# A change to a kernel

A Trainium2 kernel in raw Bass. Each change is traced through the code before it is run; then its result is given, and at the end why.

## The inputs

From the reference program:

~~~python
kernel_name = 'mk_lm_tower_d1_tok_ids512_r4_b3e938'
~~~

The reference program's inputs, by name, type and shape:

~~~text
x: int32 [32, 96]
L0_tok_emb: float32 [8000, 128]
L0_tok_Wq: float32 [128, 128]
L0_tok_bq: float32 [128]
L0_tok_Wk: float32 [128, 128]
L0_tok_bk: float32 [128]
L0_tok_Wv: float32 [128, 128]
L0_tok_bv: float32 [128]
L0_tok_attn_scale: float32 [128]
L0_tok_Wo: float32 [128, 128]
L0_tok_bo: float32 [128]
L0_tok_g1: float32 [128]
L0_tok_beta1: float32 [128]
L0_tok_W1: float32 [128, 512]
L0_tok_bf1: float32 [512]
L0_tok_W2: float32 [512, 128]
L0_tok_bf2: float32 [128]
L0_tok_g2: float32 [128]
L0_tok_beta2: float32 [128]
L0_attn_Wq: float32 [1024, 128]
L0_attn_Wk: float32 [1024, 128]
L0_attn_Wv: float32 [1024, 128]
L0_attn_Wo: float32 [128, 1024]
L0_ffn_ln1_g: float32 [128]
L0_ffn_ln1_b: float32 [128]
L0_ffn_Wr: float32 [128, 64]
L0_ffn_codebook: float32 [64, 64]
L0_ffn_W1: float32 [64, 128, 512]
L0_ffn_b1: float32 [64, 512]
L0_ffn_W2: float32 [64, 512, 128]
L0_ffn_b2: float32 [64, 128]
L0_ffn_Ws1: float32 [128, 256]
L0_ffn_bs1: float32 [256]
L0_ffn_Ws2: float32 [256, 128]
L0_ffn_bs2: float32 [128]
L0_ffn_ffln_g: float32 [128]
L0_ffn_ffln_b: float32 [128]
L0_ffn_Wf1: float32 [128, 512]
L0_ffn_bf1: float32 [512]
L0_ffn_Wf2: float32 [512, 128]
L0_ffn_bf2: float32 [128]
~~~

## The kernel

This version passes the check below. Parts that the changes do not touch are left out, as marked.

~~~python
from contextlib import ExitStack
import concourse.bass as bass
import numpy as np
from concourse import mybir
F32 = mybir.dt.float32
I32 = mybir.dt.int32
U32 = mybir.dt.uint32
ACT = mybir.ActivationFunctionType
ALU = mybir.AluOpType
AX = mybir.AxisListType
B, N, D = 32, 96, 128
G = 2
PAIRS = B // G
TN = G * N
T = B * N
VOCAB, DFF, H = 8000, 512, 8
FC = DFF // D
E, DR, TOPK, DSH = 64, 64, 2, 256
SC2 = DSH // D
TILE = 128
SLOTS = 16
ROWS_AHEAD = 8
BLOCK = 8
FIXED = 52
LEAST = 3
MOST = -(-((T * TOPK - E) // TILE + E - FIXED) // BLOCK)
MAXT = FIXED + MOST * BLOCK
SURE = FIXED + LEAST * BLOCK
RESULTS_AHEAD = 3
RESULT_SEMS = 4
TABN = E * T
QG = 4
SPLIT = 2
QM = N // (QG * SPLIT)
CQ = 3
CPB = QM // CQ
CH = G * CPB
CW = SPLIT * QG * CQ * N
TRING = 4
DEPTH = 5
VC = D + 2
EPS_TOK, EPS = 1e-6, 1e-5
SCALE = 1.0 / float(D) ** 0.5
TEMP = 0.7
SHARED = 0.25
MASKED = 1.0e30
DVE_LINKS = 14
WCOLS = 2 * DFF + FC + D
ROWS = ["bo", "g2", "beta2", "bs2", "fbf2"]
def known(value):
    return isinstance(value, int)
def wait(eng, sem, value, most=None):
    if known(value):
        if most is not None:
            value = min(value, most)
        if value <= 0:
            return
    eng.wait_ge(sem, value)
def in_turns(eng, body, loop=None):
    first, past = DEPTH, PAIRS - 1
    for n in range(-1, first):
        body(n)
    if loop is not None:
        loop.enter(first)
    with eng.Fori(first, past) as n:
        if loop is not None:
            loop.at(n)
        body(n)
    if loop is not None:
        loop.leave(past)
    for n in range(past, PAIRS + DEPTH):
        body(n)
def at(n, k, stage, *which):
    p = n - k
    if not known(p) or 0 <= p < PAIRS:
        stage(p, *which)
def program(nc, io, out):
    with ExitStack() as ctx:
        def sb(name, shape, dt=F32):
            return ctx.enter_context(nc.sbuf_tensor(name, shape, dt))
        def ps(name):
            return ctx.enter_context(nc.psum_tensor(name, [128, 512], F32))
        tok_dram = nc.dram_tensor("tok_dram", (TOPK * T, D), F32).ap()
        tab_dram = nc.dram_tensor("tab_dram", (TABN, 1), I32).ap()
        eo_dram = nc.dram_tensor("eo_dram", (MAXT * TILE, D), F32).ap()
        ident = sb("ident", [128, 128])
        tri = sb("tri", [N, N])
        ones = sb("ones", [N, 128])
        mask = sb("mask", [N, N])
        pe_rows = sb("pe_rows", [N, D])
        iota_e = sb("iota_e", [128, E])
        iota_t = sb("iota_t", [128, 1])
        row = {n: sb("row_" + n, [N, D]) for n in ROWS}
        b1f2 = sb("b1f2", [D, 1])
        x1bT = sb("x1bT", [D, TN])
        wqk = sb("wqk", [D, 2, D])
        wvT = sb("wvT", [D, D])
        wo = sb("wo", [D, D])
        wvo = sb("wvo", [D, D])
        bv_all = sb("bv_all", [D, N])
        v_bias = sb("v_bias", [N, D])
        w1 = sb("w1", [D, DFF])
        w2 = sb("w2", [D, FC, D])
        arena = sb("arena", [128, SLOTS * WCOLS])
        wslot = arena[:, :].rearrange("p (s c) -> p s c", s=SLOTS)
        raw = arena[:, TRING * CW:TRING * CW + 4 * H * D].rearrange("p (a n) -> p a n", a=4)
        mh = sb("mh", [D, H * D])
        vo = sb("vo", [D, H * D])
        wr = sb("wr", [D, DR])
        cbT = sb("cbT", [DR, E])
        ws1 = sb("ws1", [D, DSH])
        ws2 = sb("ws2", [D, SC2, D])
        wf1 = sb("wf1", [D, DFF])
        wf2 = sb("wf2", [D, FC, D])
        cols = sb("cols", [D, 11 + FC + SC2 + FC])
        bq, bk, ascale = cols[:, 0:1], cols[:, 1:2], cols[:, 2:3]
        ln1_g, ln1_b, ffln_g, ffln_b = (cols[:, i:i + 1] for i in range(3, 7))
        bv, g1, beta1, bf2 = (cols[:, i:i + 1] for i in range(7, 11))
        bf1 = cols[:, 11:11 + FC]
        bs1 = cols[:, 11 + FC:11 + FC + SC2]
        fbf1 = cols[:, 11 + FC + SC2:]
        apad = sb("apad", [D, 64])
        neghalf = sb("neghalf", [N, 2 * G])
        bs2q = sb("bs2q", [N, D])
        tok_i = sb("tok_i", [N, B], I32)
        tok_f = sb("tok_f", [N, B])
        neg_f = sb("neg_f", [N, B])
        eidx = sb("eidx", [N, B], I32)
        choice = sb("choice", [N, B * TOPK], I32)
        res = sb("res", [N, PAIRS, G, D])
        hall = sb("hall", [D, PAIRS, TN])
        gaps = sb("gaps", [N, PAIRS * G])
        gap_e = sb("gap_e", [N, PAIRS * G])
        wts = sb("wts", [N, PAIRS, G * TOPK])
        tid_now = sb("tid_now", [N, G * TOPK], I32)
        slot_now = sb("slot_now", [N, G * TOPK], I32)
        hm = sb("hm", [N, G, D])
        xs = sb("xs", [N, G, D])
        xT = sb("xT", [D, TN])
        qT = sb("qT", [D, TN])
        bqk = sb("bqk", [D, 1])
        vrow = sb("vrow", [N, G, VC])
        nmax = sb("nmax", [128, SPLIT])
        rsum = sb("rsum", [N, G])
        p1 = sb("p1", [128, SPLIT, N])
        p1T = sb("p1T", [N, G, N])
        x1 = sb("x1", [N, G, D])
        x1h = sb("x1h", [N, G, D])
        x1T = sb("x1T", [D, TN])
        hid = sb("hid", [D, FC, TN])
        xg = sb("xg", [N, G, D])
        h0 = sb("h0", [N, G, D])
        xa = sb("xa", [N, G, D])
        xaT = sb("xaT", [D, TN])
        gT = sb("gT", [D, H, TN])
        gT_cols = gT[:, :, :].rearrange("p h n -> p (h n)")
        eo = [gT_cols[:, r * D:(r + 1) * D] for r in range(ROWS_AHEAD)]
        vv_all = sb("vv", [128, G * H * D])
        vv = vv_all[0:N, :].rearrange("p (g d) -> p g d", g=G)
        pr_all = sb("pr", [128, G * H, N])
        pr = pr_all[0:N, :, :]
        sentinel = pr_all[:, :, :].rearrange("p a n -> p (a n)").bitcast(I32)
        prT_all = sb("prT", [128, G * H * N])
        prT = prT_all[0:N, :].rearrange("p (a n) -> p a n", n=N)
        hrow = [prT_all[:, r * D:(r + 1) * D] for r in range(ROWS_AHEAD)]
        mx2 = sb("mx2", [N, G * H])
        es2 = sb("es2", [N, G * H])
        rs2 = sb("rs2", [N, G * H])
        h1n = sb("h1n", [N, G, D])
        tn = sb("tn", [N, G, D])
        rT = sb("rT", [DR, TN])
        top = sb("top", [N, G, 8])
        topi = sb("topi", [N, G, 8], U32)
        topf = sb("topf", [N, PAIRS * G * TOPK])
        oh = sb("oh", [N, G, TOPK, E])
        ohs = sb("ohs", [N, G, E])
        cums = sb("cums", [N, G, E])
        cum = cums[:, 0, :]
        rjunk = sb("rjunk", [N, G * TOPK, E])
        rank = sb("rank", [N, G * TOPK])
        slotf = sb("slotf", [N, PAIRS * G * TOPK])
        first = sb("first", [N, G * TOPK])
        places = sb("places", [N, PAIRS * G * TOPK], I32)
        base = sb("base", [MAXT, E])
        stat = {n: sb("stat_" + n, [N, G, 6]) for n in ("x1", "x2", "h0", "h1")}
        mv = {n: sb("mv_" + n, [N, G, 2]) for n in ("x1", "x2", "h0", "h1")}
        rstd = {n: sb("rstd_" + n, [N, G]) for n in ("x1", "x2", "h0")}
        ve = {n: sb("ve_" + n, [N, G]) for n in ("x1", "x2", "h0")}
        ve_h = sb("ve_h", [N, 2 * G])
        rstd_h = sb("rstd_h", [N, 2 * G])
        cntf = sb("cntf", [MAXT, E])
        cnti = sb("cnti", [MAXT, E], I32)
        ntf = sb("ntf", [MAXT, E])
        tend = sb("tend", [MAXT, E])
        le = sb("le", [MAXT, E])
        lejunk = sb("lejunk", [MAXT, E])
        tcol = sb("tcol", [MAXT, 8])
        ui = sb("ui", [MAXT, 1], I32)
        tinfo = sb("tinfo", [MAXT, 4])
        ttab = sb("ttab", [1, MAXT + 2], I32)
        trow = sb("trow", [MAXT, 1], I32)
        idrows = vv_all[0:MAXT, 0:TILE].bitcast(I32)
        idf = vv_all[0:MAXT, TILE:2 * TILE]
        iall = vv_all[:, 2 * TILE:2 * TILE + MAXT].bitcast(I32)
        igather = sb("igather", [TILE, BLOCK], I32)
        hbT = sb("hbT", [D, 2, TILE])
        act_h = sb("act_h", [D, 2, DFF])
        zeros = act_h[:, :, :].rearrange("p a n -> p (a n)")
        ring = [arena[:, i * CW:(i + 1) * CW] for i in range(TRING)]
        er = arena[0:N, 0:PAIRS * G * TOPK * D].rearrange("p (a j d) -> p a j d", a=PAIRS, j=G * TOPK)
        sh = sb("sh", [D, SC2, TN])
        of = sb("of", [N, G, D])
        hm1, hm2, rh, rh2, fn, fT, fh = x1, xs, x1h, xg, xa, xT, hid
        fstat, fmv, fve, frstd = stat["x1"], mv["x1"], ve["x1"], rstd["x1"]
        b_s, b_qk, b_o, b_t, b_y = ps("b_s"), ps("b_qk"), ps("b_o"), ps("b_t"), ps("b_y")
        big = [ps("big0"), ps("big1"), ps("big2")]
        p_score = b_s[:, 0:SPLIT * N].rearrange("p (s n) -> p s n", s=SPLIT)
        p_k = b_qk[:, TN:2 * TN]
        p_vp = b_y[0:N, 0:G * D].rearrange("p (g n) -> p g n", g=G)
        p_rT = b_y[0:DR, 0:TN]
        p_lg = b_y[0:N, 288:288 + G * E].rearrange("p (g e) -> p g e", g=G)
        p_att = b_y[0:N, 0:G * VC].rearrange("p (g n) -> p g n", g=G)
        p_y = b_y[0:N, 0:G * D].rearrange("p (g n) -> p g n", g=G)
        p_ranks = b_y[0:N, 320:320 + G * E]
        p_rank = p_ranks.rearrange("p (g n) -> p g n", g=G)
        p_o = b_o[0:N, 0:G * D].rearrange("p (g n) -> p g n", g=G)
        s = {n: ctx.enter_context(nc.semaphore("s_" + n)) for n in [
            "ids", "ld_a", "ld_b", "late", "consts", "gate", "pool_c", "tab_init", "setup_mm", "setup",
            "raw_mm", "raw_ev", "emb0", "emb1", "emb2", "xs", "kept", "xs_t", "xT", "qk", "qk_ev", "add", "tanh", "score",
            "nmax", "exp1", "p1t", "p1T", "vp", "vp_ev", "att", "x1", "x1h", "x1_t", "x1T", "x1bT", "f", "f_ev", "y2",
            "x2", "h0_rows", "xa", "xa_t", "xaT", "hg", "hg_ev", "hv", "hv_ev", "s2", "s2_ev", "exp2", "rs2", "pn",
            "t2", "t2_ev", "o_init", "o", "h1n", "res", "tn", "tn_t", "hT", "r", "rT", "lg", "routed", "gap",
            "oh", "rank_ps", "rank", "slot", "tid", "scat", "tn_st", "gap_e", "wts", "chain",
            *[f"{m}_{n}" for m in ("var", "rstd") for n in ("x1", "x2", "h0", "h1")],
            "cnt", "tinfo", "trow", "ttab", "idrows", "idf", "ids_t", "iall", "cg", "zeros", "cleared", "places",
            *[f"w{i}" for i in range(SLOTS)], *[f"{n}{r}" for n in ("h", "st") for r in range(ROWS_AHEAD)],
            "tr", "hbT", "g1", "silu", "g2", "eo",
            *[f"er{i}" for i in range(RESULT_SEMS)], "sh_ps", "sh", "ys", "fve", "frstd", "fn", "fT_ps",
            "fT", "f1", "fa", "f2", "of", "out"]}
        s_w = [s[f"w{i}"] for i in range(SLOTS)]
        s_h, s_st = ([s[f"{n}{r}"] for r in range(ROWS_AHEAD)] for n in ("h", "st"))
        BANK_S = [big[1], big[0], big[2], big[0]]
        BANK_T = [big[1], big[2], big[0], big[2]]
        BANK_G = [big[0], big[1], big[2], big[0]]
        BANK_V = [big[1], big[2], big[0], big[1]]
        block = ctx.enter_context(nc.Block())
        def gate(eng, sem, value):
            eng.wait_ge(sem, value)
            eng.sem_inc(s["gate"], 1)
        def blocks_less(eng, n):
            at = MAXT + n
            return eng.value_load(ttab[0:1, at:at + 1], min_val=LEAST - n, max_val=MOST - n)
        def number(t):
            return t if known(t) else t[0] * BLOCK + (FIXED + t[1])
        def of_ring(t, size):
            return (t if known(t) else FIXED + t[1]) % size
        def uses(t, size):
            if known(t):
                return t // size + 1
            r = FIXED + t[1]
            return t[0] + len(range(r % size, FIXED, size)) + 1
        def next_tile(t):
            if known(t):
                return t + 1 if t + 1 < FIXED else (0, 0)
            return (t[0], t[1] + 1) if t[1] + 1 < BLOCK else (t[0] + 1, 0)
        def tile_less(t, n):
            if known(t):
                return t - n
            if t[1] >= n:
                return (t[0], t[1] - n)
            return (t[0] - 1, t[1] - n + BLOCK) if not known(t[0]) or t[0] > 0 else FIXED + t[1] - n
        def of_pair(t, p):
            return t[:, bass.ds(p * G * TOPK, G * TOPK)]
        def pair_of(t, p):
            return t[:, bass.ds(p, 1), :, :].rearrange("p a g d -> p (a g) d")
        @block.sync
        def _(sp):
            def load(dst, src, sem):
                sp.dma_start(dst, src).then_inc(sem, 16)
            load(tok_i[:, :], io["x"], s["ids"])
            load(ident[:, :], io["ident"], s["ld_a"])
            load(pe_rows[:, :], io["pe"], s["ld_a"])
            load(wqk[:, 0, :], io["L0_tok_Wq"], s["ld_a"])
            load(wqk[:, 1, :], io["L0_tok_Wk"], s["ld_a"])
            load(cols[:, :], io["cols"], s["ld_a"])
            load(wvT[:, :], io["tok_WvT"], s["ld_b"])
            load(wo[:, :], io["L0_tok_Wo"], s["ld_b"])
            for n in ROWS:
                load(row[n][:, :], io["row_" + n].partition_broadcast(N), s["ld_b"])
            for i, n in enumerate(["Wq", "Wk", "Wv", "WoT"]):
                load(raw[:, i, :].rearrange("p (h d) -> p h d", h=H),
                     io["attn_" + n].rearrange("(h k) d -> k h d", h=H), s["late"])
            load(w1[:, :], io["L0_tok_W1"], s["late"])
            load(w2[:, :, :], io["L0_tok_W2"].rearrange("(c p) n -> p c n", p=D), s["late"])
            load(mask[:, :], io["mask"], s["late"])
            load(wr[:, :], io["L0_ffn_Wr"], s["late"])
            load(cbT[:, :], io["cbT"], s["late"])
            load(tri[:, :], io["tri"], s["late"])
            load(ws1[:, :], io["L0_ffn_Ws1"], s["late"])
            load(ws2[:, :, :], io["L0_ffn_Ws2"].rearrange("(c p) n -> p c n", p=D), s["late"])
            load(wf1[:, :], io["L0_ffn_Wf1"], s["late"])
            load(wf2[:, :, :], io["L0_ffn_Wf2"].rearrange("(c p) n -> p c n", p=D), s["late"])
            sp.wait_ge(s["pool_c"], 9)
            load(tab_dram.rearrange("(p n) a -> p (n a)", p=128), sentinel, s["tab_init"])
            sp.wait_ge(s["zeros"], 1)
            load(eo_dram[SURE * TILE:, :].rearrange("(p a) d -> p (a d)", p=128)
                 .rearrange("p (b n) -> p b n", n=2 * DFF),
                 zeros.unsqueeze(1).to_broadcast([128, (MAXT - SURE) * D // (2 * DFF), 2 * DFF]), s["cleared"])
            def store_tokens(p):
                gate(sp, s["tn"], p + 1)
                rows = tok_dram[bass.ds(p * TN * TOPK, TN * TOPK), :]
                for k in range(TOPK):
                    sp.dma_start(rows.rearrange("(g n k) d -> n g k d", g=G, k=TOPK)[:, :, k, :],
                                 tn[:, :, :]).then_inc(s["tn_st"], 16)
            store_tokens(0)
            with sp.Fori(1, PAIRS) as p:
                store_tokens(p)
            sp.wait_ge(s["cleared"], 16)
            sp.wait_ge(s["ttab"], 1)
            def load_expert(t):
                slot = of_ring(t, SLOTS)
                e = sp.value_load(ttab[0:1, bass.ds(number(t), 1)], min_val=0, max_val=E - 1)
                sp.dma_start(wslot[:, slot, :], io["wpack"][bass.ds(e, 1), :, :]).then_inc(s_w[slot], 16)
            def store_rows(t):
                if known(t):
                    sp.wait_ge(s["eo"], t + 1)
                else:
                    gate(sp, s["eo"], number(t) + 1)
                r = of_ring(t, ROWS_AHEAD)
                sp.dma_start(eo_dram.rearrange("(t p) d -> t p d", p=TILE)[bass.ds(number(t), 1), :, :]
                             .rearrange("a p d -> (a p) d"), eo[r]).then_inc(s_st[r], 16)
            for t in range(SLOTS):
                load_expert(t)
            for t in range(FIXED):
                store_rows(t)
                if t + SLOTS < FIXED:
                    load_expert(t + SLOTS)
                elif of_ring((0, t + SLOTS - FIXED), SLOTS) == t % SLOTS and t + SLOTS < FIXED + BLOCK:
                    load_expert((0, t + SLOTS - FIXED))
            blocks = blocks_less(sp, 0)
            with sp.Fori(0, blocks - 1) as v:
                for r in range(BLOCK):
                    store_rows((v, r))
                    load_expert((v + 1, r))
            last = blocks_less(sp, 1)
            for r in range(BLOCK):
                store_rows((last, r))
            def store_out(p):
                gate(sp, s["of"], p + 1)
                sp.dma_start(out[bass.ds(p * G, G), :, :].rearrange("g n d -> n g d"),
                             of[:, :, :]).then_inc(s["out"], 16)
            store_out(0)
            with sp.Fori(1, PAIRS) as p:
                store_out(p)
            sp.wait_ge(s["out"], 16 * PAIRS)
            sp.wait_ge(s["tn_st"], 16 * TOPK * PAIRS)
        @block.gpsimd
        def _(pool):
            pool.memset(apad[:, :], 0.0).then_inc(s["pool_c"], 1)
            pool.memset(vrow[:, :, :], 1.0).then_inc(s["pool_c"], 1)
            pool.memset(ones[:, :], 1.0).then_inc(s["pool_c"], 1)
            pool.memset(neghalf[:, :], -0.5).then_inc(s["pool_c"], 1)
            def gather_emb(pairs, sem):
                for p in pairs:
                    for g in range(G):
                        b = p * G + g
                        pool.indirect_dma_start(
                            res[:, p, g, :], None, io["L0_tok_emb"],
                            bass.IndirectOffsetOnAxis(ap=eidx[:, b:b + 1].bitcast(U32), axis=0),
                            bounds_check=VOCAB - 1, oob_is_err=False).then_inc(sem, 16)
            pool.wait_ge(s["ids"], 17)
            gather_emb(range(0, 1), s["emb0"])
            gather_emb(range(1, 3), s["emb1"])
            pool.memset(sentinel, TOPK * T).then_inc(s["pool_c"], 1)
            pool.memset(cum, 0.0).then_inc(s["pool_c"], 1)
            pool.iota(choice[:, :], [[TOPK * N, B], [1, TOPK]], base=0, channel_multiplier=TOPK)\
                .then_inc(s["pool_c"], 1)
            pool.iota(iota_e[:, :], [[1, E]], base=0, channel_multiplier=0,
                      allow_small_or_imprecise_dtypes=True).then_inc(s["pool_c"], 1)
            pool.iota(iota_t[:, :], [[1, 1]], base=0, channel_multiplier=1,
                      allow_small_or_imprecise_dtypes=True).then_inc(s["pool_c"], 1)
            pool.memset(zeros, 0.0).then_inc(s["zeros"], 1)
            gather_emb(range(3, PAIRS), s["emb2"])
            def keep_x(p):
                pool.wait_ge(s["xs"], p + 1)
                pool.tensor_copy(pair_of(res, p), xs[:, :, :]).then_inc(s["kept"], 1)
            def root(p, n):
                pool.wait_ge(s["var_" + n], p + 1)
                pool.tensor_tensor(rstd[n][:, :], ve[n][:, :], neghalf[:, 0:G], ALU.pow)\
                    .then_inc(s["rstd_" + n], 1)
            def roots_h1(p):
                pool.wait_ge(s["var_h1"], p + 1)
                pool.tensor_tensor(rstd_h[:, :], ve_h[:, :], neghalf[:, :], ALU.pow).then_inc(s["rstd_h1"], 1)
            def normalise(p, k):
                pool.wait_ge(s["rs2"], 4 * p + k + 1)
                v = pr[:, 4 * k:4 * k + 4, :]
                pool.tensor_tensor(v, v, rs2[:, 4 * k:4 * k + 4].unsqueeze(2).to_broadcast([N, 4, N]),
                                   ALU.mult).then_inc(s["pn"], 1)
            def take_ids(p):
                if known(p) and p == 0:
                    pool.wait_ge(s["tab_init"], 16)
                if not (known(p) and p == 0):
                    gate(pool, s["scat"], p * 16 * G * TOPK)
                pool.tensor_copy(tid_now[:, :], choice[:, bass.ds(p * G * TOPK, G * TOPK)]).then_inc(s["tid"], 1)
                gate(pool, s["slot"], p + 1)
                gate(pool, s["tid"], p + 1)
            def scatter_ids(p, g):
                for k in range(TOPK):
                    j = g * TOPK + k
                    pool.indirect_dma_start(
                        tab_dram, bass.IndirectOffsetOnAxis(ap=slot_now[:, j:j + 1].bitcast(U32), axis=0),
                        tid_now[:, j:j + 1], None, bounds_check=TABN - 1,
                        oob_is_err=False).then_inc(s["scat"], 16)
            def body(n):
                at(n, 2, root, "x2")
                at(n, 3, normalise, 2)
                at(n, 2, root, "h0")
                at(n, 3, normalise, 3)
                at(n, 5, scatter_ids, 1)
                at(n, 1, root, "x1")
                at(n, 4, take_ids)
                at(n, 2, normalise, 0)
                at(n, -1, keep_x)
                at(n, 3, roots_h1)
                at(n, 4, scatter_ids, 0)
                at(n, 2, normalise, 1)
            in_turns(pool, body)
            pool.wait_ge(s["o"], PAIRS)
            pool.memset(prT_all[:, 0:ROWS_AHEAD * D], 0.0).then_inc(s["zeros"], 1)
            pool.wait_ge(s["scat"], 16 * TOPK * B)
            pool.wait_ge(s["tinfo"], 1)
            pool.indirect_dma_start(
                idrows[:, :], None, tab_dram.rearrange("(a b) n -> a (b n)", b=TILE),
                bass.IndirectOffsetOnAxis(ap=trow[:, :].bitcast(U32), axis=0),
                bounds_check=TABN // TILE - 1, oob_is_err=False).then_inc(s["idrows"], 16)
            pool.wait_ge(s["tn_st"], 16 * TOPK * PAIRS)
            pool.wait_ge(s["iall"], 1)
            pool.wait_ge(s["zeros"], 2)
            def gather_tile(t):
                if not known(t):
                    gate(pool, s["cg"], t[0] * BLOCK + t[1] + 1)
                if not known(t) or t >= ROWS_AHEAD:
                    gate(pool, s["tr"], number(t) - ROWS_AHEAD + 1)
                r = of_ring(t, ROWS_AHEAD)
                at = iall[:, t:t + 1] if known(t) else igather[:, t[1]:t[1] + 1]
                pool.indirect_dma_start(
                    hrow[r], None, tok_dram,
                    bass.IndirectOffsetOnAxis(ap=at.bitcast(U32), axis=0),
                    bounds_check=TOPK * T - 1, oob_is_err=False).then_inc(s_h[r], 16)
            for t in range(FIXED):
                gather_tile(t)
            blocks = blocks_less(pool, 0)
            for r in range(BLOCK):
                gather_tile((0, r))
            with pool.Fori(1, blocks) as v:
                for r in range(BLOCK):
                    gather_tile((v, r))
            def gather_results(p):
                for j in range(G * TOPK):
                    c = p * G * TOPK + j
                    pool.indirect_dma_start(
                        er[:, p, j, :], None, eo_dram,
                        bass.IndirectOffsetOnAxis(ap=places[:, c:c + 1].bitcast(U32), axis=0),
                        bounds_check=MAXT * TILE - 1, oob_is_err=False).then_inc(s[f"er{p % RESULT_SEMS}"], 16)
            def rstd_last(p):
                pool.wait_ge(s["fve"], p + 1)
                pool.tensor_tensor(frstd[:, :], fve[:, :], neghalf[:, 0:G], ALU.pow).then_inc(s["frstd"], 1)
            pool.wait_ge(s["places"], 1)
            for r in range(BLOCK):
                gate(pool, s_st[of_ring((0, r), ROWS_AHEAD)], (blocks + (uses((0, r), ROWS_AHEAD) - 1)) * 16)
            for p in range(RESULTS_AHEAD):
                gather_results(p)
            for p in range(PAIRS):
                rstd_last(p)
                if p + RESULTS_AHEAD < PAIRS:
                    gather_results(p + RESULTS_AHEAD)
        @block.scalar
        def _(act):
            act.preload_act_table(ACT.Exp)
            def tanh(p, c):
                act.wait_ge(s["add"], p * CH + c + 1)
                v = ring[c % TRING]
                act.activation(v, v, ACT.Tanh).then_inc(s["tanh"], 1)
            def xT_copy(p):
                act.wait_ge(s["xs_t"], p + 1)
                act.activation(xT[:, :], b_t[:, 0:TN], ACT.Identity).then_inc(s["xT"], 1)
            def exp1(p):
                act.wait_ge(s["nmax"], p + 1)
                for x in range(SPLIT):
                    last = act.activation(p1[:, x, :], p_score[:, x, :], ACT.Exp, bias=nmax[:, x:x + 1])
                last.then_inc(s["exp1"], 1)
            def x1T_affine(p):
                act.wait_ge(s["x1_t"], p + 1)
                act.activation(x1T[:, :], b_t[:, 0:TN], ACT.Identity, bias=beta1, scale=g1).then_inc(s["x1T"], 1)
                act.activation(x1bT[:, :], b_t[:, 0:TN], ACT.Identity, bias=b1f2[:, :], scale=g1)\
                    .then_inc(s["x1bT"], 1)
            def relu(p, k):
                act.wait_ge(s["f"], 2 * p + k + 1)
                for j in range(2):
                    c = 2 * k + j
                    last = act.activation(hid[:, c, :], [big[2], big[1]][k][:, j * TN:(j + 1) * TN], ACT.Relu,
                                          bias=bf1[:, c:c + 1])
                last.then_inc(s["f_ev"], 1)
            def xaT_copy(p):
                act.wait_ge(s["xa_t"], p + 1)
                act.activation(xaT[:, :], b_t[:, 0:TN], ACT.Identity).then_inc(s["xaT"], 1)
            def g_copy(p, k):
                act.wait_ge(s["hg"], 4 * p + k + 1)
                act.activation(gT[:, 2 * k:2 * k + 2, :].rearrange("p a n -> p (a n)"),
                               BANK_G[k][:, 0:2 * TN], ACT.Identity).then_inc(s["hg_ev"], 1)
            def vv_copy(p, k):
                act.wait_ge(s["hv"], 4 * p + k + 1)
                act.activation(vv[:, k // 2, (k % 2) * 512:(k % 2 + 1) * 512],
                               BANK_V[k][0:N, :], ACT.Identity).then_inc(s["hv_ev"], 1)
            def exp2(p, k):
                act.wait_ge(s["s2_ev"], 4 * p + k + 1)
                for j in range(4 * k, 4 * k + 4):
                    last = act.activation(pr[:, j, :], pr[:, j, :], ACT.Exp, bias=mx2[:, j:j + 1],
                                          scale=-1.0, accum_out=es2[:, j:j + 1])
                last.then_inc(s["exp2"], 1)
            def prT_copy(p, k):
                act.wait_ge(s["t2"], 4 * p + k + 1)
                act.activation(prT[:, 4 * k:4 * k + 4, :].rearrange("p a n -> p (a n)"),
                               BANK_T[k][0:N, 0:4 * N], ACT.Identity).then_inc(s["t2_ev"], 1)
            def hT_affine(p):
                act.wait_ge(s["tn_t"], p + 1)
                act.activation(hall[:, bass.ds(p, 1), :].rearrange("p a n -> p (a n)"), b_t[:, 0:TN],
                               ACT.Identity, bias=ln1_b, scale=ln1_g).then_inc(s["hT"], 1)
            def rT_copy(p):
                act.wait_ge(s["r"], p + 1)
                act.activation(rT[:, :], p_rT, ACT.Identity).then_inc(s["rT"], 1)
            def body(n):
                at(n, 0, tanh, 1)
                at(n, 1, exp1)
                at(n, 3, exp2, 2)
                at(n, 4, hT_affine)
                at(n, 0, tanh, 2)
                at(n, 3, prT_copy, 0)
                at(n, 3, exp2, 3)
                at(n, 4, rT_copy)
                at(n, 0, tanh, 3)
                at(n, 3, prT_copy, 1)
                at(n, 3, prT_copy, 2)
                at(n, 3, vv_copy, 3)
                at(n, 2, xaT_copy)
                at(n, 3, prT_copy, 3)
                at(n, 0, tanh, 4)
                at(n, 2, g_copy, 0)
                at(n, 2, g_copy, 1)
                at(n, 0, tanh, 5)
                at(n, 2, g_copy, 2)
                at(n, 2, g_copy, 3)
                at(n, -1, xT_copy)
                at(n, 2, vv_copy, 0)
                at(n, 0, tanh, 6)
                at(n, 2, vv_copy, 1)
                at(n, 1, x1T_affine)
                at(n, 2, vv_copy, 2)
                at(n, 2, exp2, 0)
                at(n, 0, tanh, 7)
                at(n, 1, relu, 0)
                at(n, 1, relu, 1)
                at(n, -1, tanh, 0)
                at(n, 2, exp2, 1)
            act.wait_ge(s["ld_a"], 16 * 5)
            in_turns(act, body)
            act.wait_ge(s["gap"], PAIRS)
            act.activation(gap_e[:, :], gaps[:, :], ACT.Exp, scale=1.0 / TEMP).then_inc(s["gap_e"], 1)
            act.preload_act_table(ACT.Silu)
            def silu(t):
                act.wait_ge(s["g1"], number(t) + 1)
                i, slot = of_ring(t, 2), of_ring(t, SLOTS)
                for c in range(FC):
                    last = act.activation(act_h[:, i, c * TILE:(c + 1) * TILE],
                                          big[i][:, c * TILE:(c + 1) * TILE], ACT.Silu,
                                          bias=wslot[:, slot, 2 * DFF + c:2 * DFF + c + 1])
                last.then_inc(s["silu"], 1)
            def gather_index(v, r):
                h = s_h[of_ring((0, r), ROWS_AHEAD)]
                if not known(v):
                    gate(act, h, 16 * (uses((v, r), ROWS_AHEAD) - 1))
                elif v > 0:
                    act.wait_ge(h, 16 * (uses((v, r), ROWS_AHEAD) - 1))
                act.activation(igather[:, r:r + 1], iall[:, bass.ds(number((v, r)), 1)], ACT.Identity)\
                    .then_inc(s["cg"], 1)
            for t in range(FIXED):
                if t == FIXED - 2 * BLOCK:
# ... lines 588 to 602 left out
            def silu_shared(p):
                act.wait_ge(s["sh_ps"], p + 1)
                for c in range(SC2):
                    last = act.activation(sh[:, c, :], b_t[:, c * TN:(c + 1) * TN], ACT.Silu,
                                          bias=bs1[:, c:c + 1])
                last.then_inc(s["sh"], 1)
            def silu_last(p):
                for c in range(FC):
                    if c % 2 == 0:
                        act.wait_ge(s["f1"], 2 * p + c // 2 + 1)
                    act.activation(fh[:, c, :], big[c // 2][:, (c % 2) * TN:(c % 2 + 1) * TN],
                                   ACT.Silu, bias=fbf1[:, c:c + 1]).then_inc(s["fa"], 1)
            def f_affine(p):
                act.wait_ge(s["fT_ps"], p + 1)
                act.activation(fT[:, :], b_o[:, 0:TN], ACT.Identity, bias=ffln_b, scale=ffln_g)\
                    .then_inc(s["fT"], 1)
            def step(p):
                silu_last(p - 1)
                silu_shared(p + 1)
                f_affine(p)
# ... lines 623 to 632 left out
        def _(dve):
            class Chain:
                count, base, first = 0, None, 0
                def __init__(self, links):
                    self.links, self.marks = links, {}
                def link(self, ins):
                    self.count += 1
                    ins.then_inc(s["chain"], 1)
                def now(self):
                    return self.count if self.base is None else self.base + self.count
                def wait(self):
                    dve.wait_ge(s["chain"], self.now())
                def gate(self):
                    gate(dve, s["chain"], self.now())
                def mark(self, name):
                    self.marks[name] = self.now()
                def wait_for(self, name):
                    dve.wait_ge(s["chain"], self.marks[name])
                def gate_for(self, name):
                    gate(dve, s["chain"], self.marks[name])
                def enter(self, n):
                    self.start, self.first = self.count, n
                def at(self, n):
                    self.base = n * self.links + (self.start - self.first * self.links)
                    self.count = 0
                def leave(self, n):
                    assert self.count == self.links, self.count
                    self.base, self.count = None, self.start + (n - self.first) * self.links
# ... lines 661 to 675 left out
            def qk_evac(p):
                dve.wait_ge(s["qk"], p + 1)
                wait(dve, s["add"], p * CH)
                dve.tensor_scalar(qT[:, :], b_qk[:, 0:TN], bqk[:, :], None, ALU.add).then_inc(s["qk_ev"], 1)
                dve.wait_ge(s["qk_ev"], p + 1)
            def add(p, c):
                wait(dve, s["score"], p * CH + c - TRING + 1)
                g, cc = c // CPB, c % CPB
                qv = qT[:, g * N:(g + 1) * N].rearrange("p (x m) -> p x m", m=QM)[:, :, CQ * cc:CQ * cc + CQ]
                kv = p_k[:, g * N:(g + 1) * N]
                dve.tensor_tensor(
                    ring[c % TRING].rearrange("p (x m n) -> p x m n", m=CQ, n=N),
                    qv.unsqueeze(3).to_broadcast([D, SPLIT * QG, CQ, N]),
                    kv.unsqueeze(1).unsqueeze(1).to_broadcast([D, SPLIT * QG, CQ, N]), ALU.add)\
                    .then_inc(s["add"], 1)
# ... lines 691 to 702 left out
            def setup(p):
                if not (known(p) and p == 0):
                    return
                dve.wait_ge(s["setup_mm"], 1)
                dve.wait_ge(s["ld_b"], 16 * (2 + len(ROWS)))
                dve.tensor_scalar(bs2q[:, :], row["bs2"][:, :], SHARED, None, ALU.mult)
                dve.tensor_copy(wvo[:, :], big[0][:, 0:D])
                ch.link(dve.tensor_tensor(v_bias[:, :], big[0][0:N, D:2 * D], row["bo"][:, :], ALU.add))
                gate(dve, s["chain"], ch.now())
                dve.sem_inc(s["setup"], 1)
# ... lines 713 to 723 left out
            def v_rows(p):
                dve.wait_ge(s["vp"], p + 1)
                wait(dve, s["att"], p)
                dve.tensor_tensor(vrow[:, :, 0:D], p_vp, v_bias[:, :].unsqueeze(1).to_broadcast([N, G, D]),
                                  ALU.add).then_inc(s["vp_ev"], 1)
            def softmax1_max(p):
                dve.wait_ge(s["score"], CH * (p + 1))
                dve.tensor_reduce(nmax[:, :], p_score, AX.X, ALU.max, negate=True).then_inc(s["nmax"], 1)
            def p1T_copy(p):
                dve.wait_ge(s["p1t"], p + 1)
                dve.tensor_copy(p1T[:, :, :].rearrange("p g (x m) -> p x g m", m=QM),
                                b_t[0:N, 0:SPLIT * 128].rearrange("p (x r) -> p x r", r=32)[:, :, 0:G * QM]
                                .rearrange("p x (g m) -> p x g m", g=G)).then_inc(s["p1T"], 1)
            def stats(n, x):
                for g in range(G):
                    last = dve.bn_stats(stat[n][:, g, :], x[:, g, :])
                ch.link(last)
                ch.mark("stat_" + n)
            def means(p, n):
                ch.gate_for("stat_" + n)
                for g in range(G):
                    last = dve.bn_aggr(mv[n][:, g, :], stat[n][:, g, :])
                ch.link(last)
                ch.mark("mv_" + n)
            def variance(p, n):
                ch.wait_for("mv_" + n)
                if n != "h1":
                    dve.tensor_scalar(ve[n][:, :], mv[n][:, :, 1], EPS if n == "h0" else EPS_TOK, None,
                                      ALU.add).then_inc(s["var_" + n], 1)
                else:
                    dve.tensor_scalar(ve_h[:, 0:G], mv[n][:, :, 1], EPS, None, ALU.add)
                    dve.tensor_scalar(ve_h[:, G:2 * G], mv[n][:, :, 1], 1.0 + EPS, EPS * EPS, ALU.mult, ALU.add)\
                        .then_inc(s["var_h1"], 1)
            def x1_sums(p):
                dve.wait_ge(s["att"], p + 1)
                ch.link(dve.reciprocal(rsum[:, :], p_att[:, :, D]))
                ch.mark("rsum")
            def x1_rows(p):
                dve.wait_ge(s["kept"], p + 1)
                ch.wait_for("rsum")
                for g in range(G):
                    last = dve.scalar_tensor_tensor(x1[:, g, :], p_att[:, g, 0:D], rsum[:, g:g + 1],
                                                    pair_of(res, p)[:, g, :], ALU.mult, ALU.add)
                last.then_inc(s["x1"], 1)
            def x1_stats(p):
                dve.wait_ge(s["x1"], p + 1)
                stats("x1", x1)
            def x1_norm(p):
                dve.wait_ge(s["rstd_x1"], p + 1)
                for g in range(G):
                    last = dve.tensor_scalar(x1h[:, g, :], x1[:, g, :], mv["x1"][:, g, 0:1], rstd["x1"][:, g:g + 1],
                                             ALU.subtract, ALU.mult)
                last.then_inc(s["x1h"], 1)
            def x2_stats(p):
                dve.wait_ge(s["y2"], p + 1)
                stats("x2", p_y)
            def x2_rows(p):
                ch.wait_for("mv_x2")
                for g in range(G):
                    last = dve.scalar_tensor_tensor(xg[:, g, :], p_y[:, g, :], mv["x2"][:, g, 0:1],
                                                    row["g2"][:, :], ALU.subtract, ALU.mult)
                last.then_inc(s["x2"], 1)
            def x2_norm(p):
                dve.wait_ge(s["rstd_x2"], p + 1)
                dve.wait_ge(s["x2"], p + 1)
                wait(dve, s["o_init"], p)
                for g in range(G):
                    last = dve.scalar_tensor_tensor(h0[:, g, :], xg[:, g, :], rstd["x2"][:, g:g + 1],
                                                    row["beta2"][:, :], ALU.mult, ALU.add)
                last.then_inc(s["h0_rows"], 1)
            def h0_stats(p):
                dve.wait_ge(s["h0_rows"], p + 1)
                stats("h0", h0)
            def xa_norm(p):
                dve.wait_ge(s["rstd_h0"], p + 1)
                for g in range(G):
                    last = dve.tensor_scalar(xa[:, g, :], h0[:, g, :], mv["h0"][:, g, 0:1], rstd["h0"][:, g:g + 1],
                                             ALU.subtract, ALU.mult)
                last.then_inc(s["xa"], 1)
            def mask_max(p, k):
                if known(p) and p == 0:
                    dve.wait_ge(s["tab_init"], 16)
                gate(dve, s["s2"], 4 * p + k + 1)
                for j in range(4):
                    h = 4 * k + j
                    last = dve.tensor_tensor_reduce(
                        pr[:, h, :], BANK_S[k][0:N, j * N:(j + 1) * N], mask[:, :],
                        1.0, 3.0e38, ALU.add, ALU.min, mx2[:, h:h + 1])
                last.then_inc(s["s2_ev"], 1)
            def inv_sums(p, k):
                dve.wait_ge(s["exp2"], 4 * p + k + 1)
                dve.reciprocal(rs2[:, 4 * k:4 * k + 4], es2[:, 4 * k:4 * k + 4]).then_inc(s["rs2"], 1)
            def h1_stats(p):
                dve.wait_ge(s["o"], p + 1)
                stats("h1", p_o)
# ... lines 819 to 842 left out
            def chosen(p):
                dve.wait_ge(s["routed"], p + 1)
                ch.link(dve.tensor_copy(of_pair(topf, p).rearrange("p (g k) -> p g k", g=G), topi[:, :, 0:TOPK]))
                ch.mark("topf")
            def one_hot(p):
                ch.wait_for("topf")
                ch.link(dve.tensor_tensor(
                    oh[:, :, :, :].rearrange("p g k e -> p (g k) e"),
                    iota_e[0:N, :].unsqueeze(1).to_broadcast([N, G * TOPK, E]),
                    of_pair(topf, p).unsqueeze(2).to_broadcast([N, G * TOPK, E]), ALU.is_equal))
                ch.mark("oh")
            def both_hot(p):
                ch.wait_for("oh")
                ch.link(dve.tensor_tensor(ohs[:, :, :], oh[:, :, 0, :], oh[:, :, 1, :], ALU.add))
                ch.mark("ohs")
            def counted(p):
                ch.wait_for("ohs")
                dve.tensor_tensor(cums[:, 1, :], cums[:, 0, :], ohs[:, 0, :], ALU.add).then_inc(s["oh"], 1)
# ... lines 861 to 966 left out
            dve.wait_ge(s["ttab"], 1)
            dve.wait_ge(s["idrows"], 16)
            dve.tensor_copy(idf, idrows).then_inc(s["idf"], 1)
            dve.wait_ge(s["ids_t"], 1)
            dve.tensor_copy(iall, b_o[:, 0:MAXT]).then_inc(s["iall"], 1)
# ... lines 972 to 984 left out
            def hb_affine(t):
                dve.wait_ge(s["tr"], number(t) + 1)
                dve.tensor_scalar(hbT[:, of_ring(t, 2), :], b_t[:, 0:TILE], ln1_g, ln1_b, ALU.mult, ALU.add)\
                    .then_inc(s["hbT"], 1)
            def eo_copy(t):
                dve.wait_ge(s["g2"], number(t) + 1)
                r = of_ring(t, ROWS_AHEAD)
                if not known(t) or t >= ROWS_AHEAD:
                    dve.wait_ge(s_st[r], (uses(t, ROWS_AHEAD) - 1) * 16)
                dve.tensor_tensor(eo[r], [b_s, b_qk][of_ring(t, 2)][:, 0:D],
                                  wslot[:, of_ring(t, SLOTS), 2 * DFF + FC:], ALU.add).then_inc(s["eo"], 1)
            def find_places(p):
                for j in range(G * TOPK):
                    c = p * G * TOPK + j
                    last = dve.scalar_tensor_tensor(rjunk[:, j, :], iota_e[0:N, :], topf[:, c:c + 1], base[0:N, :],
                                                    ALU.is_equal, ALU.mult)
                ch.link(last)
                ch.wait()
                ch.link(dve.tensor_reduce(first[:, :], rjunk[:, :, :], AX.X, ALU.add))
                ch.wait()
                ch.link(dve.tensor_tensor(of_pair(slotf, p), of_pair(slotf, p), first[:, :], ALU.add))
# ... lines 1006 to 1025 left out
            def mixture(p):
# ... lines 1027 to 1052 left out
                for g in range(G):
                    last = dve.tensor_scalar(fn[:, g, :], hm[:, g, :], fmv[:, g, 0:1], frstd[:, g:g + 1],
                                             ALU.subtract, ALU.mult)
                last.then_inc(s["fn"], 1)
            def keep_rh(p):
                if not (isinstance(p, int) and p == 0):
                    dve.wait_ge(s["of"], p)
                ch2.wait()
                ch2.link(dve.tensor_tensor(rh[:, :, :], rh2[:, :, :],
                                           row["fbf2"][:, :].unsqueeze(1).to_broadcast([N, G, D]), ALU.add))
            def output(p):
                dve.wait_ge(s["f2"], p + 1)
                ch2.wait()
                if not (isinstance(p, int) and p == 0):
                    dve.wait_ge(s["out"], 16 * p)
                for g in range(G):
                    last = dve.tensor_tensor(of[:, g, :], [b_s, b_qk][g][0:N, 0:D], rh[:, g, :], ALU.add)
                last.then_inc(s["of"], 1)
# ... lines 1071 to 1079 left out
        def _(pe):
# ... lines 1081 to 1095 left out
            def xs_turn(p):
                pe.wait_ge(s["xs"], p + 1)
                for g in range(G):
                    last = pe.transpose(b_t[:, g * N:(g + 1) * N], xs[:, g, :], ident[0:N, 0:N])
                last.then_inc(s["xs_t"], 1)
            def qk(p):
                pe.wait_ge(s["xT"], p + 1)
                wait(pe, s["add"], p * CH)
                for i in range(2):
                    last = pe.matmul(b_qk[:, i * TN:(i + 1) * TN], wqk[:, i, :], xT[:, :], start=True, stop=True)
                last.then_inc(s["qk"], 1)
            def setup(p):
                if not (known(p) and p == 0):
                    return
                pe.wait_ge(s["ld_b"], 16 * (2 + len(ROWS)))
                pe.matmul(big[0][:, 0:D], wvT[:, :], wo[:, :], start=True, stop=True)
                pe.matmul(big[0][0:N, D:2 * D], bv_all[:, :], wo[:, :], start=True, stop=True)\
                    .then_inc(s["setup_mm"], 1)
            def v_rows(p):
                if known(p) and p == 0:
                    pe.wait_ge(s["setup"], 1)
                wait(pe, s["routed"], p - 3)
                wait(pe, s["x1"], p)
                for g in range(G):
                    last = pe.matmul(p_vp[:, g, :], xT[:, g * N:(g + 1) * N], wvo[:, :], start=True, stop=True)
                last.then_inc(s["vp"], 1)
# ... lines 1122 to 1134 left out
            def p1_turn(p):
                pe.wait_ge(s["exp1"], p + 1)
                wait(pe, s["hT"], p - 2)
                for x in range(SPLIT):
                    last = pe.transpose(b_t[0:N, x * 128:(x + 1) * 128], p1[:, x, :], ident[:, :])
                last.then_inc(s["p1t"], 1)
            def attend1(p):
                pe.wait_ge(s["p1T"], p + 1)
                pe.wait_ge(s["vp_ev"], p + 1)
                wait(pe, s["x2"], p)
                wait(pe, s["rT"], p - 2)
                for g in range(G):
                    last = pe.matmul(p_att[:, g, :], p1T[:, g, :], vrow[:, g, :], start=True, stop=True)
                last.then_inc(s["att"], 1)
            def x1_turn(p):
                pe.wait_ge(s["x1h"], p + 1)
                wait(pe, s["xT"], p + 3, PAIRS)
                for g in range(G):
                    last = pe.transpose(b_t[:, g * N:(g + 1) * N], x1h[:, g, :], ident[0:N, 0:N])
                last.then_inc(s["x1_t"], 1)
# ... lines 1155 to 1179 left out
            def xa_turn(p):
                pe.wait_ge(s["xa"], p + 1)
                for g in range(G):
                    last = pe.transpose(b_t[:, g * N:(g + 1) * N], xa[:, g, :], ident[0:N, 0:N])
                last.then_inc(s["xa_t"], 1)
# ... lines 1185 to 1199 left out
            def heads_v(p, k):
                if k < 3:
                    pe.wait_ge(s["hg_ev"], 4 * p + 2 + k)
                else:
                    pe.wait_ge(s["t2_ev"], 4 * p + 1)
                g = k // 2
                pe.matmul(BANK_V[k][0:N, :], xaT[:, g * N:(g + 1) * N],
                          vo[:, (k % 2) * 512:(k % 2 + 1) * 512], start=True, stop=True).then_inc(s["hv"], 1)
# ... lines 1208 to 1232 left out
            def o_begin(p):
                wait(pe, s["res"], p)
                pe.matmul(b_o[0:N, 0:G * D], ident[0:N, 0:N], h0[:, :, :].rearrange("p g d -> p (g d)"),
                          start=True, stop=False).then_inc(s["o_init"], 1)
            def attend2(p, k):
                pe.wait_ge(s["t2_ev"], 4 * p + k + 1)
                pe.wait_ge(s["hv_ev"], 4 * p + k + 1)
                g = k // 2
                for h in range((k % 2) * 4, (k % 2) * 4 + 4):
                    last = pe.matmul(p_o[:, g, :], prT[:, g * H + h, :], vv[:, g, h * D:(h + 1) * D],
                                     start=False, stop=(k == 3 and h == H - 1))
                if k == 3:
                    last.then_inc(s["o"], 1)
            def tn_turn(p):
                pe.wait_ge(s["tn"], p + 1)
                for g in range(G):
                    last = pe.transpose(b_t[:, g * N:(g + 1) * N], tn[:, g, :], ident[0:N, 0:N])
                last.then_inc(s["tn_t"], 1)
            def router(p):
                pe.wait_ge(s["hT"], p + 1)
                wait(pe, s["x2"], p + 3, PAIRS)
                pe.matmul(p_rT, wr[:, :], hall[:, bass.ds(p, 1), :].rearrange("p a n -> p (a n)"),
                          start=True, stop=True).then_inc(s["r"], 1)
            def logits(p):
                pe.wait_ge(s["rT"], p + 1)
                for g in range(G):
                    last = pe.matmul(p_lg[:, g, :], rT[:, g * N:(g + 1) * N], cbT[:, :], start=True, stop=True)
                last.then_inc(s["lg"], 1)
            def ranks(p):
                pe.wait_ge(s["oh"], p + 1)
                wait(pe, s["vp_ev"], p + 5, PAIRS)
                pe.matmul(p_ranks, tri[:, :], ohs[:, :, :].rearrange("p g e -> p (g e)"), start=True, stop=False)
                pe.matmul(p_ranks, ones[:, 0:N], cums[:, :, :].rearrange("p g e -> p (g e)"),
                          start=False, stop=True).then_inc(s["rank_ps"], 1)
# ... lines 1267 to 1323 left out
            def tile_turn(t):
                if not known(t) or t > 0:
                    pe.wait_ge(s["hbT"], number(t))
                r = of_ring(t, ROWS_AHEAD)
                pe.wait_ge(s_h[r], 16 * uses(t, ROWS_AHEAD))
                pe.transpose(b_t[:, 0:TILE], hrow[r], ident[:, :]).then_inc(s["tr"], 1)
            def expert1(t):
                slot = of_ring(t, SLOTS)
                pe.wait_ge(s["hbT"], number(t) + 1)
                pe.wait_ge(s_w[slot], 16 * uses(t, SLOTS))
                for c in range(FC):
                    last = pe.matmul(big[of_ring(t, 2)][:, c * TILE:(c + 1) * TILE],
                                     wslot[:, slot, c * D:(c + 1) * D],
                                     hbT[:, of_ring(t, 2), :], start=True, stop=True)
                last.then_inc(s["g1"], 1)
# ... lines 1339 to 1349 left out
            def block(v, more=True):
                for r in range(BLOCK):
                    expert1((v, r))
                    if more or r < BLOCK - 1:
                        tile_turn(next_tile((v, r)))
                    expert2(tile_less((v, r), 1))
# ... lines 1356 to 1368 left out
            def shared1(p):
                if not (isinstance(p, int) and p == 0):
                    pe.wait_ge(s["sh"], p)
                for c in range(SC2):
                    last = pe.matmul(b_t[:, c * TN:(c + 1) * TN], ws1[:, c * D:(c + 1) * D],
                                     hall[:, bass.ds(p, 1), :].rearrange("p a n -> p (a n)"),
                                     start=True, stop=True)
                last.then_inc(s["sh_ps"], 1)
            def shared2(p):
                pe.wait_ge(s["sh"], p + 1)
                if not (isinstance(p, int) and p == 0):
                    pe.wait_ge(s["fve"], p)
                for g in range(G):
                    for c in range(SC2):
                        last = pe.matmul(p_y[:, g, :], sh[:, c, g * N:(g + 1) * N], ws2[:, c, :],
                                         start=(c == 0), stop=(c == SC2 - 1))
                last.then_inc(s["ys"], 1)
            def f_turn(p):
                pe.wait_ge(s["fn"], p + 1)
                for g in range(G):
                    last = pe.transpose(b_o[:, g * N:(g + 1) * N], fn[:, g, :], ident[0:N, 0:N])
                last.then_inc(s["fT_ps"], 1)
            def last1(p):
                pe.wait_ge(s["fT"], p + 1)
                if not (isinstance(p, int) and p == 0):
                    pe.wait_ge(s["fa"], FC * p)
                for c in range(FC):
                    last = pe.matmul(big[c // 2][:, (c % 2) * TN:(c % 2 + 1) * TN], wf1[:, c * D:(c + 1) * D],
                                     fT[:, :], start=True, stop=True)
                    if c % 2:
                        last.then_inc(s["f1"], 1)
            def last2(p):
                if not (isinstance(p, int) and p == 0):
                    pe.wait_ge(s["of"], p)
                for c in range(FC):
                    pe.wait_ge(s["fa"], FC * p + c + 1)
                    for g in range(G):
                        last = pe.matmul([b_s, b_qk][g][0:N, 0:D], fh[:, c, g * N:(g + 1) * N], wf2[:, c, :],
                                         start=(c == 0), stop=(c == FC - 1))
                last.then_inc(s["f2"], 1)
# ... lines 1409 to 1414 left out
            def step(p):
                shared2(p)
                last1(p - 1)
                if not (isinstance(p, int) and p == PAIRS - 1):
                    shared1(p + 1)
                last2(p - 1)
                f_turn(p)
# ... lines 1422 to 1461 left out
def kernel(**inputs):
    import concourse.bacc as bacc
    from concourse.bass_utils import run_bass_kernel_spmd
    nc = bacc.Bacc("TRN2", target_bir_lowering=False, num_devices=1)
    arrays = _inputs(inputs)
    io = {n: nc.dram_tensor("in_" + n, a.shape, mybir.dt.from_np(a.dtype), kind="ExternalInput").ap()
          for n, a in arrays.items()}
    out = nc.dram_tensor("out", (B, N, D), F32, kind="ExternalOutput").ap()
    program(nc, io, out)
    r = run_bass_kernel_spmd(nc, [{"in_" + n: a for n, a in arrays.items()}], core_ids=[0])
    return r.results[0]["out"]
~~~

## The check

Each version is built for the chip and then run in the instruction-level simulator with its race detector on. The run must end, and the outputs must be finite and agree with the reference within bounds. A version can fail by a data race, a semaphore race, a deadlock, NaN or inf, wrong values, a read of memory that it has not written, or a refusal by the build. The simulator fills memory that was never written with NaN and refuses most reads of bytes that still belong to an earlier tile.

## Change 1, to the kernel above

~~~diff
--- before.py
+++ after.py
@@ -384,6 +384,7 @@
             def keep_x(p):
                 pool.wait_ge(s["xs"], p + 1)
                 pool.tensor_copy(pair_of(res, p), xs[:, :, :]).then_inc(s["kept"], 1)
+            pool.tensor_scalar(fn[:, :, :], fn[:, :, :], 11.3, None, ALU.mult)
             def root(p, n):
                 pool.wait_ge(s["var_" + n], p + 1)
                 pool.tensor_tensor(rstd[n][:, :], ve[n][:, :], neghalf[:, 0:G], ALU.pow)\
~~~

### Trace

1. The diff has one hunk. It adds `pool.tensor_scalar(fn[:, :, :], fn[:, :, :], 11.3, None, ALU.mult)` at the indentation of the GpSimd block body, between two `def`s. It reads and writes `fn` in SBUF in place, shape [96, 2, 128] fp32. It carries no wait and no `then_inc`. No PSUM bank, semaphore or allocation changes.

2. Which bytes are `fn`? The line `hm1, hm2, rh, rh2, fn, fT, fh = x1, xs, x1h, xg, xa, xT, hid` pairs by position: hm1=x1, hm2=xs, rh=x1h, rh2=xg, fn=xa, fT=xT, fh=hid. So `fn` is `xa = sb("xa", [N, G, D])`, its own tensor of 2·128·4 = 1024 bytes on each of 96 partitions, not a view of `arena`, `vv` or `prT`.

3. When is it issued? The `def`s emit nothing where they stand, so the instruction is emitted once, outside every loop. Before it on the Pool queue come four memsets, `pool.wait_ge(s["ids"], 17)`, the gathers for pair 0 and pairs 1 and 2, two memsets, three iotas, `pool.memset(zeros, 0.0)` and `gather_emb(range(3, PAIRS), s["emb2"])`. After it comes `in_turns(pool, body)`. The only wait ahead of it is on `ids`.

4. Is the operand legal? Both sides are SBUF, so the GpSimd ban on PSUM does not apply. The dtype is fp32, the scalar is an immediate, and the 96 partitions start at 0. No printed line gives a ground for refusal at build.

5. Who writes `xa` before this read? The Pool memsets cover `apad`, `vrow`, `ones`, `neghalf`, `sentinel` (over `pr_all`), `cum` and `zeros` (over `act_h`); none is `xa`. The SP loads go to `tok_i`, `ident`, `pe_rows`, `wqk`, `cols`, `wvT`, `wo`, the rows, `raw` and the later weights; none is `xa`. The gathers write `res`. The printed writers are `xa_norm` (`dve.tensor_scalar(xa[:, g, :], h0[:, g, :], ...)`) and the final-phase `dve.tensor_scalar(fn[:, g, :], hm[:, g, :], ...)`.

6. Could `xa_norm(0)` run before the new instruction? It opens with `dve.wait_ge(s["rstd_h0"], p + 1)`, value 1 for p = 0. The only printed increment of `rstd_h0` is in Pool's `root(p, "h0")`, placed by `at(n, 2, root, "h0")`. The turns run from n = -1: at n = -1, 0, 1 the pair n - 2 is -3, -2, -1 and is skipped; at n = 2 it is pair 0. That instruction lies three turns after the new one on the same queue. The Trainium skill, GPSIMD Engine Reference, says that each Q7 core starts the next Pool instruction once it has finished its share of the current one, and that completion needs all eight cores. Cores 0 to 5 serve partitions 0 to 95 in both instructions, so the increment follows each core's share of the new multiply. The first printed write of `xa` comes after the new read on every schedule.

7. The final-phase write under the name `fn` sits in the last phase, tied to `frstd`, which Pool produces in `rstd_last` after all turns. It is later still. The DVE preamble and body order and the PE weight products are left out, so an early use of `xa` there cannot be seen. On the printed lines the new instruction reads 96 × 1024 bytes that nothing has written.

8. Do those contents reach an output? `xa_norm` rewrites both g = 0 and g = 1 in full without reading `xa`, and `xa_turn` waits on `pe.wait_ge(s["xa"], p + 1)` before it reads. For p = 0, 7 and 15 the thresholds are 1, 8 and 16, each after a full rewrite. NaN × 11.3 stays in `xa` and is overwritten at pair 0, so the final values are untouched. Wrong values are excluded, and NaN exists only in the result of the unwritten read.

9. Neighbours and a race. The preceding memset and gathers touch other tensors, and the next Pool work is `keep_x(0)` on `xs` and `res`. The new write against the DVE write in `xa_norm(0)` has no semaphore of its own; it rests on the later `rstd_h0` increment and the per-core order of step 6. A detector complaint there is possible, but it would arise at turn 2, well after the read.

10. Semaphore counts are unchanged, since nothing is incremented, waited on or removed, and no hang follows.

11. Ranking. The read of never-written `xa` is certain on every schedule and happens before the first turn; the check lists such a read as a failure. NaN on the way is its consequence, and the write-after-write report is only possible and later. The forecast is a failure on the read of unwritten memory.

Verdict before the run: it reads memory that it has not written, or goes out of bounds (chance of passing: 6 in 100).

### Result

The version read memory that it had not written, or went out of bounds.

~~~text
RuntimeError: Attempt to read data for sbuf tensor xa (id: 69) accessed memory that's uninitialized
~~~

## Trying a fix

Steps 2, 5 and 7 found it: the message's uninitialized `xa` (id: 69) is the tensor behind `fn`, read by the added `pool.tensor_scalar`. A repair that keeps the multiply must write `fn` fully first, with a wait or an explicit drain between the two.

~~~diff
--- before.py
+++ after.py
@@ -235,5 +235,5 @@
             "cnt", "tinfo", "trow", "ttab", "idrows", "idf", "ids_t", "iall", "cg", "zeros", "cleared", "places",
             *[f"w{i}" for i in range(SLOTS)], *[f"{n}{r}" for n in ("h", "st") for r in range(ROWS_AHEAD)],
-            "tr", "hbT", "g1", "silu", "g2", "eo",
+            "tr", "hbT", "g1", "silu", "g2", "eo", "fn_init",
             *[f"er{i}" for i in range(RESULT_SEMS)], "sh_ps", "sh", "ys", "fve", "frstd", "fn", "fT_ps",
             "fT", "f1", "fa", "f2", "of", "out"]}
@@ -385,5 +385,8 @@
                 pool.wait_ge(s["xs"], p + 1)
                 pool.tensor_copy(pair_of(res, p), xs[:, :, :]).then_inc(s["kept"], 1)
-            pool.tensor_scalar(fn[:, :, :], fn[:, :, :], 11.3, None, ALU.mult)
+            pool.memset(fn[:, :, :], 0.0).then_inc(s["fn_init"], 1)
+            pool.wait_ge(s["fn_init"], 1)
+            pool.tensor_scalar(fn[:, :, :], fn[:, :, :], 11.3, None, ALU.mult).then_inc(s["fn_init"], 1)
+            pool.wait_ge(s["fn_init"], 2)
             def root(p, n):
                 pool.wait_ge(s["var_" + n], p + 1)
~~~

The memset covers every byte that the multiply reads, and the wait for 1 orders the two. The wait for 2 puts every later Pool increment, `rstd_h0` included, after the multiply, so `xa_norm(0)` overwrites the zeros safely. One more semaphore joins 152 listed, and only Pool touches it, so no other count moves. The remaining risk is a left-out early use of `xa`, which looks unlikely. Chance of passing: 91 in 100.

The patched version passed the check.

The run confirms that `fn` is written before the multiply; it was not run on a chip. The patch cures the read and keeps the multiply, which now scales only zeros. By step 6's rule each Q7 core finishes its own share first, and both instructions cover the same partitions. No run tested either wait alone.

## Why change 1 failed

The deciding rule comes from the check: a version can fail by a read of memory that it has not written, and an in-place multiply is a read of its own output. Before the change the remaining printed readers were ordered behind a write, as `xa_turn` is by `pe.wait_ge(s["xa"], p + 1)` and `f_turn` by `pe.wait_ge(s["fn"], p + 1)`.

By the printed code only the checker objects: the scaled leftover bytes reach no output. On a chip this is not run.

The trace in hindsight. Steps 2, 5 and 6 decided it, and they hold. Step 7 left open an early write in the left-out DVE and PE lines; the message shows that no such write covered all of those bytes before the read. Step 4 held: the build accepted the instruction. The write-after-write report that step 9 held possible could not show in the failing run, since the read stopped the simulation first. The patched version keeps the Pool write and passed, but with a wait for the multiply added, so its run does not tell whether step 6's order alone would have satisfied the detector.

To carry over. For any added instruction that reads a tensor, an in-place one included, resolve each input's alias to its allocated tensor, find where in the engine's stream the instruction is emitted, and check that a write of the bytes it reads is ordered before it.
